# A change to a kernel

A Trainium2 kernel in raw Bass. Each change is traced through the code before it is run; then its result is given, and at the end why.

## The inputs

From the reference program:

~~~python
kernel_name = 'mk_seq_postln_d2_jaxref_r8_47fc44'
~~~

The reference program's inputs, by name, type and shape:

~~~text
L0_attn_hidden_states: float32 [4, 256, 256]
L0_attn_Wq: float32 [3072, 256]
L0_attn_Wk: float32 [3072, 256]
L0_attn_Wv: float32 [2048, 256]
L0_attn_Wo: float32 [256, 2048]
L0_ffn_W1: float32 [1024, 256]
L0_ffn_W2: float32 [256, 1024]
L0_ffn_W3: float32 [1024, 256]
L1_attn_norm1_w: float32 [256]
L1_attn_wq: float32 [256, 128]
L1_attn_wk: float32 [256, 128]
L1_attn_wv: float32 [256, 256]
L1_attn_w_ig: float32 [256, 8]
L1_attn_b_ig: float32 [8]
L1_attn_w_fg: float32 [256, 8]
L1_attn_b_fg: float32 [8]
L1_attn_w_og: float32 [256, 256]
L1_attn_mh_w: float32 [256]
L1_attn_w_out: float32 [256, 256]
L1_attn_norm2_w: float32 [256]
L1_attn_w_gate: float32 [256, 1024]
L1_attn_w_up: float32 [256, 1024]
L1_attn_w_down: float32 [1024, 256]
L1_ffn_w_gate: int8 [256, 1024]
L1_ffn_w_up: int8 [256, 1024]
L1_ffn_w_down: int8 [1024, 256]
L1_ffn_s_gate: float32 [1024]
L1_ffn_s_up: float32 [1024]
L1_ffn_s_down: float32 [256]
~~~

## The kernel

This version passes the check below. Parts that the changes do not touch are left out, as marked.

~~~python
import math
import numpy as np
import concourse.bass as bass
from concourse import mybir
from contextlib import ExitStack
F32 = mybir.dt.float32
F32R = mybir.dt.float32r
BF16 = mybir.dt.bfloat16
I8 = mybir.dt.int8
ACT = mybir.ActivationFunctionType
ALU = mybir.AluOpType
AX = mybir.AxisListType
P = 128
B, S, D = 4, 256, 256
TOK = B * S
KT = D // P
TT = S // P
H, DN, DR, DV = 16, 128, 64, 128
HG = 4
NG = H // HG
SLOTS = NG * B
PIECE = 512
GP = 10
RING = 5
FF = 1024
FT = FF // P
SCALE = 1.0 / math.sqrt(DN)
LN_EPS = 1e-5
def attention(nc, keep, x_tok, x_T, w_att, w_ffn0, w2_raw, rope, ident_d, had_d):
    xTh, xTl, WBh, WBl, xres, ident = (keep[k] for k in ("xTh", "xTl", "WBh", "WBl", "xres", "ident"))
    QKh, QKl = keep["QKh"], keep["QKl"]
    rope_f = keep["stage"][:, 0:4 * PIECE].rearrange("p (a n) -> p a n", n=PIECE)
    with ExitStack() as ctx:
        def sb(name, shape, dt):
            return ctx.enter_context(nc.sbuf_tensor(name, shape, dt))
        def pb(name, shape, dt=F32):
            return ctx.enter_context(nc.psum_tensor(name, shape, dt))
        def sem(name):
            return ctx.enter_context(nc.semaphore(name))
        Vh = sb("Vh", [P, 2, TT, PIECE], F32R)
        Vl = sb("Vl", [P, 2, TT, PIECE], F32R)
        Q2 = sb("Q2", [P, 2, HG, S], F32R)
        K2 = sb("K2", [P, 2, HG, S], F32R)
        K3 = sb("K3", [P, 2, HG, S], F32R)
        rot_h = sb("rot_h", [P, 2, 2, S], F32R)
        rot_l = sb("rot_l", [P, 2, 2, S], F32R)
        OTh = sb("OTh", [P, 2, HG, S], F32R)
        OTl = sb("OTl", [P, 2, HG, S], F32R)
        PTh = sb("PTh", [P, 2, TT, S], F32R)
        PTl = sb("PTl", [P, 2, TT, S], F32R)
        raw = sb("raw", [P, RING, PIECE], F32)
        WOh, WOl = sb("WOh", [P, 2, PIECE], F32R), sb("WOl", [P, 2, PIECE], F32R)
        w2t = sb("w2t", [P, FT, D], F32)
        x_raw = w2t[:, :, :].rearrange("p (b t) n -> p b t n", b=B)
        had = keep["stage"][:, 4 * PIECE + D:4 * PIECE + D + P]
        stats = sb("stats0", [P, B - 1, TT, 6], F32)
        mv = sb("mv0", [P, B - 1, TT, 2], F32)
        vare = sb("vare0", [P, B - 1, TT], F32)
        rstd = sb("rstd0", [P, B - 1, TT], F32)
        mhalf = sb("mhalf0", [P, TT], F32)
        tables = sb("tables", [P, 2, 2, S], F32)
        probs = sb("probs", [P, 2, TT, S], F32)
        rmax = sb("rmax", [P, 2, TT], F32)
        nmax = sb("nmax", [P, 2, TT], F32)
        rsum = sb("rsum", [P, 2, TT], F32)
        rinv = sb("rinv", [P, 2, TT], F32)
        scr_q = nc.dram_tensor("scr_q", (2, 4, 32, HG, S), F32).ap()
        scr_k = nc.dram_tensor("scr_k", (2, 4, 32, HG, S), F32).ap()
        SC = [pb(f"SC{i}", [P, TT, S]) for i in range(2)]
        PT = pb("PT", [P, TT, S])
        O = pb("O", [P, 2 * S])
        PJ = [pb(f"PJ{i}", [P, 2 * S]) for i in range(3)]
        OUT = pb("OUT", [P, TT, D])
        BANK = [0, 1, 2, 0, 1, 2, 0, 1]
        x_in = [sem(f"x_in{b}") for b in range(B)]
        tab_in = sem("tab_in")
        res_in = sem("res_in")
        x_hi = sem("x_hi")
        x_split = sem("x_split")
        raw_in = [sem(f"raw_in{i}") for i in range(RING)]
        w_hi = sem("w_hi")
        w_split = sem("w_split")
        piece_ready = sem("piece_ready")
        part_hi = sem("part_hi")
        part_split = sem("part_split")
        rope_t = sem("rope_t")
        rope_prod = sem("rope_prod")
        rope_sum = sem("rope_sum")
        rope_hi = sem("rope_hi")
        rope_lo = sem("rope_lo")
        spill_q = sem("spill_q")
        spill_k = sem("spill_k")
        stack_q = sem("stack_q")
        stack_k = sem("stack_k")
        scores_ready = sem("scores_ready")
        rmax_ready = sem("rmax_ready")
        nmax_ready = sem("nmax_ready")
        exp_ready = sem("exp_ready")
        rinv_ready = sem("rinv_ready")
        probs_ready = sem("probs_ready")
        pT_ready = sem("pT_ready")
        pT_hi = sem("pT_hi")
        pT_split = sem("pT_split")
        head_ready = sem("head_ready")
        oT_hi = sem("oT_hi")
        oT_split = sem("oT_split")
        out_ready = sem("out_ready")
        acc_done = sem("acc_done")
        w2_in = sem("w2_in")
        tiles_done = sem("tiles_done")
        tail_ready = sem("tail_ready")
        tail_hi = sem("tail_hi")
        had_split = sem("had_split")
        xt_split = sem("xt_split")
        mh_set = sem("mh_set")
        ln_stats = sem("ln_stats")
        ln_aggr = sem("ln_aggr")
        ln_var = sem("ln_var")
        rstd_ready = sem("rstd_ready")
        x_new = sem("x_new")
        def weights(i, hi):
            return (WBh if hi else WBl)[:, i, :] if i < 8 else (WOh if hi else WOl)[:, i - 8, :]
        place, spare, butterflies = list(range(FT)), FT, []
        for step in (1, 2, 4):
            for i in range(FT):
                if not i & step:
                    a, b = place[i], place[i + step]
                    butterflies += [(spare, a, b, ALU.add), (b, a, b, ALU.subtract)]
                    place[i], spare = spare, a
        EARLY_MAX = (0, 1, 2)
        ACC_STEP = 1
        TAIL = [(0, 1), (2,), (3, 4), (5,)]
        def w2_tile(i):
            return w2t[:, i, :] if i < FT else keep["stage"][:, 4 * PIECE:4 * PIECE + D]
        def w_down(hi, i):
            return (QKh if hi else QKl)[:, 0, i, :]
        def x_chunk(hi, c):
            return (xTh if hi else xTl)[:, :, c * S:(c + 1) * S]
        block = ctx.enter_context(nc.Block())
        @block.sync
        def _(sp):
            def spill(s, k, i):
                scr, spilled = ((scr_q, spill_q), (scr_k, spill_k))[i]
                for part, src, done in ((0, rot_h, rope_hi), (1, rot_l, rope_lo)):
                    sp.wait_ge(done, 2 * s + i + 1)
                    for half in range(2):
                        sp.dma_start(scr[k % 2, 2 * part + half].rearrange("p j n -> j p n"),
                                     src[:, i, half, :].bitcast(F32)).then_inc(spilled, 16)
            def fill(s, k):
                par = k % 2
                sp.wait_ge(piece_ready, 8 * s + 2)
                sp.wait_ge(spill_q, 64 * (s + 1))
                sp.dma_start(Q2[:, par, :, :].bitcast(F32),
                             scr_q[par].rearrange("r p j n -> (r p) j n")).then_inc(stack_q, 16)
                sp.wait_ge(spill_k, 64 * (s + 1))
                for dst, r in ((K2, 0), (K3, 2)):
                    for half in range(2):
                        sp.dma_start(dst[64 * half:64 * half + 64, par, :, :].bitcast(F32),
                                     scr_k[par, r:r + 2].rearrange("r p j n -> (r p) j n")).then_inc(stack_k, 16)
            def load_x(b):
                sp.dma_start(x_raw[:, b, :, :], x_T.rearrange("(t p) (b n) -> b p t n", p=P, b=B)[b]).then_inc(x_in[b], 16)
            def load_first(i):
                sp.dma_start(raw[:, i, :], w_att[0, :, i, :]).then_inc(raw_in[i], 16)
            load_x(0)
            load_first(0)
            load_first(1)
            sp.dma_start(tables[:, :, :, :], rope).then_inc(tab_in, 16)
            for i in range(2, RING):
                load_first(i)
            sp.dma_start(ident[:, :], ident_d).then_inc(tab_in, 16)
# ... lines 171 to 219 left out
        def _(pe):
# ... lines 221 to 284 left out
            def values(u, s, k, j, first):
                if j == 0:
                    pe.wait_ge(part_split, 6 * s + 6)
                pe.wait_ge(pT_split, u + 1)
                if not first:
                    pe.wait_ge(oT_split, u)
                heads = slice(j * DV, (j + 1) * DV)
                last = three(O[:, 0:S], [(Vh[:, k % 2, t, heads], Vl[:, k % 2, t, heads]) for t in range(TT)],
                             [(PTh[:, j % 2, t, :], PTl[:, j % 2, t, :]) for t in range(TT)])
                last.then_inc(head_ready, 1)
            def output(s, k, first):
                if k % 4 == 0:
                    pe.wait_ge(w_split, GP * ((s // 4 if isinstance(s, int) else group[0]) + 1))
                pe.wait_ge(oT_split, 4 * s + 4)
                if not first:
                    pe.wait_ge(acc_done, s)
                for t in range(TT):
                    rows = slice(t * P, (t + 1) * P)
                    last = three(OUT[:, t, :], [(OTh[:, k % 2, j, rows], OTl[:, k % 2, j, rows]) for j in range(HG)],
                                 [(WOh[:, j // 2, (j % 2) * D:(j % 2 + 1) * D],
                                   WOl[:, j // 2, (j % 2) * D:(j % 2 + 1) * D]) for j in range(HG)])
                last.then_inc(out_ready, 1)
            def tail(q):
                bank = PJ[q % 3]
                if q < 3:
                    pe.wait_ge(part_split, 6 * SLOTS)
                else:
                    pe.wait_ge(tail_hi, q - 2)
                if q < 4:
                    pe.wait_ge(w2_in, 32)
                    pe.wait_ge(tiles_done, len(butterflies))
                    for i in range(2):
                        last = pe.matmul(bank[:, i * D:(i + 1) * D], had, w2_tile(place[2 * q + i]),
                                         start=True, stop=True)
                else:
                    pe.wait_ge(x_new, q - 3)
                    for f in range(KT):
                        for t in range(TT):
                            last = pe.transpose(bank[:, f * S + t * P:f * S + (t + 1) * P],
                                                xres[:, TT * (q - 4) + t, f * P:(f + 1) * P], ident[:, :])
                last.then_inc(tail_ready, 1)
            BETWEEN = [([0, 1], [2]), ([3], [4]), ([5], [6]), ([7], [])]
            def emit(s, k):
                for j in range(HG):
                    u = 4 * s + j
                    scores(s, k, j)
                    if k < 15:
                        for p in BETWEEN[j][0]:
                            piece(s + 1, k + 1, p)
                    if k > 0 or j >= 1:
                        turn_probs(u - 1, (j - 1) % 4, first=(k == 0 and j == 1))
                    if k < 15:
                        for p in BETWEEN[j][1]:
                            piece(s + 1, k + 1, p)
                    if j == 3 and k > 0:
                        output(s - 1, k - 1, first=(k == 1))
                    if k > 0 or j >= 2:
                        back = (s, k) if j >= 2 else (s - 1, k - 1)
                        values(u - 2, *back, (j - 2) % 4, first=(k == 0 and j == 2))
                    if k == 15:
                        for q in TAIL[j]:
                            tail(q)
            group = [0]
            for p in range(8):
                piece(0, 0, p)
            for s in (0, 1):
                emit(s, s)
            with pe.Fori(0, NG - 1) as g:
                group[0] = g + 1
                for k in range(2, 6):
                    emit(4 * g + k, k)
            for s in (14, 15):
                emit(s, s)
            last_u = 4 * SLOTS - 1
            turn_probs(last_u, 3, False)
            values(last_u - 1, SLOTS - 1, 15, 2, False)
            values(last_u, SLOTS - 1, 15, 3, False)
            tail(6)
            output(SLOTS - 1, 15, False)
        ORDER = [([0, 1], [2]), ([3], [4]), ([5], [6]), ([7], [])]
        def part_dst(k, p, hi):
            if p < 6:
                return (QKh if hi else QKl)[:, k % 2, p - 2, :]
            return (Vh if hi else Vl)[:, k % 2, p - 6, :]
        def plan(text):
            return [(word[0], int(word[1:])) for word in text.split()]
        START_ACT = plan("x0 w0 w1 w2 w3 p0 w4 p2 w5 p1 w6 p3 w7 p4 p5 p6 x1 p7 w8 w9 x2 x3")
        START_DVE = plan("x0 w0 w1 p0 w2 w3 p1 w4 p2 w5 w6 p3 w7 p4 p5 p6 x1 p7 w8 w9 x2 x3")
        @block.scalar
        def _(act):
            def part(s, k, p):
                if p < 2:
                    act.wait_ge(rope_sum, 4 * s + 2 * p + 2)
                    if k > 0:
                        act.wait_ge(spill_k if p else spill_q, 64 * s)
                    act.activation(rot_h[:, p, :, :], rope_f[:, 2 + p, :], ACT.Copy).then_inc(rope_hi, 1)
                else:
                    act.wait_ge(piece_ready, 8 * s + p + 1)
                    act.activation(part_dst(k, p, True), PJ[BANK[p]][:, :], ACT.Copy).then_inc(part_hi, 1)
            def exps(u, j):
                act.wait_ge(nmax_ready, u + 1)
                for t in range(TT):
                    last = act.activation(probs[:, j % 2, t, :], SC[j % 2][:, t, :], ACT.Exp, scale=SCALE,
                                          bias=nmax[:, j % 2, t:t + 1], accum_out=rsum[:, j % 2, t:t + 1])
                last.then_inc(exp_ready, 1)
            def pT(u, j):
                act.wait_ge(pT_ready, u + 1)
                act.activation(PTh[:, j % 2, :, :], PT[:, :, :], ACT.Copy).then_inc(pT_hi, 1)
            def oT(u, k, j):
                act.wait_ge(head_ready, u + 1)
                act.activation(OTh[:, k % 2, j, :], O[:, 0:S], ACT.Copy).then_inc(oT_hi, 1)
            def weight_piece(i, g, free):
                act.wait_ge(*free)
                act.wait_ge(raw_in[i % RING], 32 * g + 16 * (i // RING + 1))
                act.activation(weights(i, True), raw[:, i % RING, :], ACT.Copy).then_inc(w_hi, 1)
            def tail(q):
                act.wait_ge(tail_ready, q + 1)
                if q < 4:
                    act.wait_ge(rope_lo, 2 * SLOTS)
                    act.activation(rope_f[:, q, :], PJ[q % 3][:, :], ACT.Copy)
                    act.activation(w_down(True, q), PJ[q % 3][:, :], ACT.Copy).then_inc(tail_hi, 1)
                else:
                    act.activation(x_chunk(True, q - 4), PJ[q % 3][:, :].rearrange("p (t n) -> p t n", t=KT),
                                   ACT.Copy).then_inc(tail_hi, 1)
            REPLACED = [(), (0, 1), (2, 3), (4, 5, 6, 7)]
            def emit(s, k, g):
                for j in range(HG):
# ... lines 412 to 415 left out
                    if k < 15:
                        for p in ORDER[j][0]:
# ... lines 418 to 421 left out
                    if k < 15:
# ... lines 423 to 426 left out
                        for p in ORDER[j][1]:
# ... lines 428 to 439 left out
            for what, i in START_ACT:
                if what == "x":
                    act.wait_ge(x_in[i], 16)
                    act.activation(x_chunk(True, i), x_raw[:, i, :, :], ACT.Copy).then_inc(x_hi, 1)
                elif what == "w":
                    act.wait_ge(raw_in[i % RING], 16 * (i // RING + 1))
                    act.activation(weights(i, True), raw[:, i % RING, :], ACT.Copy).then_inc(w_hi, 1)
# ... lines 447 to 461 left out
        def _(dve):
# ... lines 463 to 526 left out
            def emit(s, k):
                for j in range(HG):
# ... lines 529 to 531 left out
                    if k < 15:
                        for p in ORDER[j][0]:
# ... lines 534 to 541 left out
                    if k < 15:
                        for p in ORDER[j][1]:
# ... lines 544 to 647 left out
HM, DQ, DH = 8, 16, 32
# ... lines 649 to 656 left out
def layers(nc, keep, wl_d, wg_d, bg_d, cols_d, mask_d, wm_d, w8_d, sdown_d, out_d):
    xTh, xTl, WBh, WBl, xres, ident, stage, QKh, QKl = (
        keep[k] for k in ("xTh", "xTl", "WBh", "WBl", "xres", "ident", "stage", "QKh", "QKl"))
    with ExitStack() as ctx:
# ... lines 661 to 664 left out
        def sem(name):
            return ctx.enter_context(nc.semaphore(name))
# ... lines 667 to 687 left out
        ssq = sb("ssq", [P, TT])
# ... lines 689 to 691 left out
        xs = sb("xs", [P, TT, D])
# ... lines 693 to 712 left out
        names = """wl_in wg_in small_in consts_set wg_hi wg_split wl_hi wl_split int8_in int8_done wm_hi wm_split
# ... lines 714 to 717 left out
            st_ready e_ready c_ready pv_ready vt_ready back_ready taken abs_ready nn_ready n2_ready sq_ready sum_ready msq_ready
            hsc_ready hs_ready ho_ready hoT_ready hoT_hi hoT_split wo_ready x1_ready x1_mid""".split()
        s_ = {n: sem("l_" + n) for n in names}
# ... lines 721 to 751 left out
        def dve_apply(dve, k, c):
# ... lines 753 to 758 left out
            if k == 3:
# ... lines 760 to 762 left out
                dve.tensor_copy(xs[:, :, :], res_v[:, c, :, :]).then_inc(s_["xs_copied"], 1)
        def rms_src(k):
            return res_v if k == 1 else x1_v
        def act_ssq(act, k, c):
# ... lines 767 to 769 left out
            for t in range(TT):
                last = act.activation(xs[:, t, :], rms_src(k)[:, c, t, :], ACT.Square, accum_out=ssq[:, t:t + 1])
            last.then_inc(s_["ssq_ready"], 1)
        def pool_rms(pool, k, c):
# ... lines 774 to 776 left out
            pool.tensor_scalar(mse[:, :], ssq[:, :], 1.0 / D, RMS_EPS, ALU.mult, ALU.add).then_inc(s_["ms_ready"], 1)
            pool.wait_ge(s_["ms_ready"], m + 1)
            pool.tensor_tensor(rrms[:, :], mse[:, :], mhalf[:, 0:TT], ALU.pow).then_inc(s_["rms_ready"], 1)
        def dve_xs(dve, k, c):
            m = N_RMS[k] + c
            dve.wait_ge(s_["rms_ready"], m + 1)
            for t in range(TT):
                last = dve.tensor_scalar(xs[:, t, :], rms_src(k)[:, c, t, :], rrms[:, t:t + 1], None, ALU.mult)
            last.then_inc(s_["xs_ready"], 1)
        def pe_T(pe, k, c):
# ... lines 787 to 795 left out
            for f in range(KT):
                for t in range(TT):
                    src = xs[:, t, f * P:(f + 1) * P] if k else res_v[:, c, t, f * P:(f + 1) * P]
# ... lines 799 to 801 left out
        def act_hi(act, k, c):
# ... lines 803 to 806 left out
            if k in W_COL:
                for f in range(KT):
                    last = act.activation(xh_v[:, f, c, :], tb[:, f, :], ACT.Copy,
                                          scale=cols[:, W_COL[k] + f:W_COL[k] + f + 1])
            else:
                last = act.activation(xh_v[:, :, c, :], tb, ACT.Copy)
# ... lines 813 to 828 left out
        def w_up(kind, t, ht, which, hi=True):
            piece, at = 4 * t + ht // 2, (ht % 2) * 2 * P + which * P
            src = WI if kind == 2 else WBh if hi else WBl
            return src[:, piece, at:at + P]
        def w_down(kind, ht, hi=True):
            if kind == 2:
                return WI[:, FT + ht // 2, (ht % 2) * D:(ht % 2 + 1) * D]
            return (WDh if hi else WDl)[:, ht, :]
# ... lines 837 to 847 left out
        def ffn_pe(pe, kind, first_hook=None):
# ... lines 849 to 864 left out
            def down(c, ht, first):
# ... lines 866 to 868 left out
                if ht == 0 and not (first and kind == 0):
                    if kind == 2 and not first:
                        pe.wait_ge(s_["scaled"], c)
                    elif kind == 1 and first:
                        pe.wait_ge(s_["taken"], B)
# ... lines 874 to 901 left out
        def ffn_act(act, kind, first_hook=None):
# ... lines 903 to 909 left out
            def hi(c, ht):
                act.wait_ge(q["gated"], FT * c + ht + 1)
                act.activation(fh[:, ht, :], gb[:, ht % 2, 0:S], ACT.Copy).then_inc(q["f_hi"], 1)
            def step(c, ht, first):
                silu(c, ht, first)
                if ht:
                    hi(c, ht - 1)
                elif not first:
                    hi(c - 1, FT - 1)
# ... lines 919 to 922 left out
                    act_hi(act, k, c)
            chunks(act, kind, step, hook, first_hook)
            hi(B - 1, FT - 1)
        def add_out(dve, kind, c):
            q = ffn_sems[kind]
            dve.wait_ge(q["down"], FT * (c + 1))
            src = OUTS[:, :, 0:D]
            if kind == 1:
                dve.wait_ge(s_["x1_mid"], B)
            if kind == 2:
                dve.wait_ge(s_["x_added"], N_ADD[4] + c)
                dve.wait_ge(s_["xt_ready"], N_T[3] + B)
                dve.tensor_tensor(xs[:, :, :], src, sdown[:, :].rearrange("p (a d) -> p a d", a=1).broadcast_to([P, TT, D]),
                                  ALU.mult).then_inc(s_["scaled"], 1)
                dve.wait_ge(s_["scaled"], c + 1)
                src = xs[:, :, :]
            dve.tensor_tensor(res_v[:, c, :, :], src, res_v[:, c, :, :], ALU.add).then_inc(s_["x_added"], 1)
        def ffn_dve(dve, kind, first_hook=None):
            q = ffn_sems[kind]
            def gate(c, ht, first):
                dve.wait_ge(q["silu"], FT * c + ht + 1)
                if not (first and ht < 2):
                    dve.wait_ge(q["f_lo"], FT * c + ht - 1)
                u, y = UG[ht % 4][:, S:2 * S], gb[:, ht % 2, 0:S]
                if kind == 2:
                    dve.scalar_tensor_tensor(y, u, cols[:, C_SU + ht:C_SU + ht + 1], ga[:, ht % 2, 0:S],
                                             ALU.mult, ALU.mult).then_inc(q["gated"], 1)
                else:
                    dve.tensor_tensor(y, u, ga[:, ht % 2, 0:S], ALU.mult).then_inc(q["gated"], 1)
            def lo(c, ht):
                dve.wait_ge(q["f_hi"], FT * c + ht + 1)
                dve.tensor_tensor(fl[:, ht, :], gb[:, ht % 2, 0:S], fh[:, ht, :].bitcast(F32),
                                  ALU.subtract).then_inc(q["f_lo"], 1)
            def step(c, ht, first):
                gate(c, ht, first)
                if ht:
                    lo(c, ht - 1)
                elif not first:
# ... lines 961 to 966 stand in the diff
        gate_sums = (X[:, 0:S], OUTS[:, 1, 0:S])
        hraw_v = hraw[:, :, :].rearrange("p t (h n) -> p t h n", h=HM)
        def mlp_place(i, hi):
            if i < FT:
                return (WBh if hi else WBl)[:, i, :]
            at = slice(2 * (i - FT), 2 * (i - FT) + 2)
            return (WDh if hi else WDl)[:, at, :].rearrange("p a d -> p (a d)")
        KIND_OF = {1: 0, 3: 1, 4: 2}
        def dve_hook(dve, k, c, ht):
            if ht == 2 and k in KIND_OF:
                add_out(dve, KIND_OF[k], c)
            if ht == (4 if k == 4 else 2) and k != 2:
                dve_stats(dve, k, c)
            if ht == (6 if k == 4 else 3) and k != 2:
                dve_apply(dve, k, c)
            if ht == 4 and k in N_RMS:
                dve_xs(dve, k, c)
            if ht == T_STEP[k] + 1 and k != 4:
                dve_lo(dve, k, c)
        def ffn_pool(pool, kind, extra=None):
            def one(k, c):
                if k != 2:
                    pool_ln(pool, k, c)
                if k in N_RMS:
                    pool_rms(pool, k, c)
            if kind:
                one(BEFORE[kind], B - 1)
            with pool.Fori(1, B) as c:
                one(AFTER[kind], c - 1)
                if extra:
                    extra(c)
        block = ctx.enter_context(nc.Block())
        @block.sync
        def _(sp):
            sp.dma_start(cols[:, :], cols_d).then_inc(s_["small_in"], 16)
            sp.dma_start(bg[:, :], bg_d).then_inc(s_["small_in"], 16)
            sp.dma_start(mask[:, :], mask_d).then_inc(s_["small_in"], 16)
# ... lines 1004 to 1036 left out
        def _(pe):
# ... lines 1038 to 1100 left out
                pe.matmul(out[:, P:S], V1[:, c, 0, h, :], w[:, P:S], start=True, stop=False)
                pe.matmul(out[:, P:S], V1[:, c, 1, h, :], w[:, S:S + P], start=False,
                          stop=True).then_inc(s_["pv_ready"], 1)
            def back(c, pair):
                pe.wait_ge(s_["vt_ready"], HM // 2 * c + pair + 1)
                if c and pair == 0:
                    pe.wait_ge(s_["taken"], c)
                for t in range(TT):
                    last = pe.transpose(OUTS[:, t, pair * P:pair * P + PAIR], gt[0:PAIR, pair % 2, t * P:(t + 1) * P],
                                        ident[0:PAIR, 0:PAIR])
                last.then_inc(s_["back_ready"], 1)
            def heads_T(c):
                pe.wait_ge(s_["ho_ready"], c + 1)
                if c:
                    pe.wait_ge(s_["x1_ready"], c)
                else:
                    pe.wait_ge(s_["enm_ready"], 1)
                for f in range(KT):
                    for t in range(TT):
                        last = pe.transpose(X[:, f * S + t * P:f * S + (t + 1) * P], ho[:, t, f * P:(f + 1) * P],
                                            ident[:, :])
                last.then_inc(s_["hoT_ready"], 1)
            def project_out(c):
                pe.wait_ge(s_["hoT_split"], c + 1)
                if c == 0:
                    pe.wait_ge(s_["wl_split"], LP)
                for t in range(TT):
                    rows = slice(t * P, (t + 1) * P)
                    last = six(X[:, t * D:(t + 1) * D], [(hTh[:, f, rows], hTl[:, f, rows]) for f in range(KT)],
                               [(WLh[:, 4, f * D:(f + 1) * D], WLl[:, 4, f * D:(f + 1) * D]) for f in range(KT)])
                last.then_inc(s_["wo_ready"], 1)
            def heads(c):
                scores(c, 0)
                for h in range(HM):
                    if h + 1 < HM:
                        scores(c, h + 1)
                    values(c, h)
                    if h == 0 and c:
# ... lines 1139 to 1149 stand in the diff
                project_gates(c)
            pe_T(pe, 1, B - 1)
            project_gates(B - 1)
            for c in range(1, B):
                project(c)
            rows_T()
            for c in range(B):
                heads(c)
            def finish_heads(k, c, ht):
                if ht == 0:
                    back(3, 3)
                if ht == 2:
                    pe_T(pe, 2, 2)
                if ht == 4:
                    heads_T(3)
                if ht == 5:
                    project_out(3)
                if ht == 7:
                    pe_T(pe, 2, 3)
            ffn_pe(pe, 1, finish_heads)
            ffn_pe(pe, 2)
        @block.scalar
        def _(act):
            ffn_act(act, 0)
            act.wait_ge(s_["wg_in"], 16)
            act.activation(WGh, wg_f, ACT.Copy).then_inc(s_["wg_hi"], 1)
            def evac(c):
                act.wait_ge(s_["qk_ready"], 2 * c + 1)
                if c:
                    act.wait_ge(s_["qk_split"], 2 * c - 1)
                act.activation(q_hi, UG[0][:, :], ACT.Copy).then_inc(s_["qk_hi"], 1)
                act.wait_ge(s_["qk_ready"], 2 * c + 2)
                act.activation(stack(c, 1), UG[1][:, :], ACT.Copy,
                               scale=cols[:, C_SIGN:C_SIGN + 1]).then_inc(s_["qk_hi"], 1)
                for t in range(TT):
                    act.wait_ge(s_["v_taken"], 2 * c + t + 1)
                    act.activation(og_v[:, c, t, :], UG[2 + t][:, D:2 * D], ACT.Sigmoid).then_inc(s_["og_ready"], 1)
            def gates():
                act.wait_ge(s_["gates_ready"], B)
                act.wait_ge(s_["bgs_ready"], 1)
                for n in range(2):
                    last = act.activation(gt[:, n, :], gate_sums[n], ACT.Tanh, scale=1.0 / CAP,
                                          bias=bgs[:, n:n + 1])
                last.then_inc(s_["gates_tanh"], 1)
                act.wait_ge(s_["gates_tanh"], 1)
                act.activation(gt[:, 1, :], gt[:, 1, :], ACT.Exp, scale=-CAP).then_inc(s_["sp_step"], 1)
                act.wait_ge(s_["sp_step"], 1)
                act.activation(gt[:, 1, :], gt[:, 1, :], ACT.Ln, bias=1.0).then_inc(s_["sp_ready"], 1)
            def exp_nm():
                act.wait_ge(s_["gcol_ready"], 1)
                act.activation(enm[:, :, :], X[:, S:2 * S].rearrange("p (t h) -> p t h", t=TT),
                               ACT.Exp).then_inc(s_["enm_ready"], 1)
            def decay(c, h):
                if h % 4 == 0:
                    act.wait_ge(s_["masked"], 2 * c + h // 4 + 1)
                if c or h >= 2:
                    act.wait_ge(s_["c_ready"], HM * c + h - 1)
                e, a, at = ga[:, h % 2, :], A[c % 2], 32 * c + h
                act.activation(e[:, 0:S], a[:, h, 0:S], ACT.Exp, scale=-1.0, bias=gcol[:, 0, at:at + 1])
                act.activation(e[:, S:S + P], a[:, h, S:S + P], ACT.Exp, scale=-1.0,
                               bias=gcol[:, 1, at:at + 1]).then_inc(s_["e_ready"], 1)
            def take_pair(c, pair):
                act.wait_ge(s_["pv_ready"], HM * c + 2 * pair + 2)
                if c or pair >= 2:
                    act.wait_ge(s_["back_ready"], HM // 2 * c + pair - 1)
                for i in range(2):
                    last = act.activation(gt[64 * i:64 * i + DH + 1, pair % 2, :],
                                          UG[2 + pair % 2][0:DH + 1, i * S:(i + 1) * S], ACT.Copy)
                last.then_inc(s_["vt_ready"], 1)
            def take(c):
# ... lines 1220 to 1228 stand in the diff
                last.then_inc(s_["sq_ready"], 1)
            def hoT(c):
                act.wait_ge(s_["hoT_ready"], c + 1)
                if c:
                    act.wait_ge(s_["wo_ready"], c)
                for f in range(KT):
                    last = act.activation(hTh[:, f, :], X[:, f * S:(f + 1) * S], ACT.Copy,
                                          scale=cols[:, C_MH + f:C_MH + f + 1])
                last.then_inc(s_["hoT_hi"], 1)
            def mlp_hi(lo_, hi_):
                for i in range(lo_, hi_):
                    act.wait_ge(wm_in[i % RING], 16 * (i // RING + 1))
                    if i == 0:
                        act.wait_ge(ffn_sems[0]["down"], FT * B)
                    act.activation(mlp_place(i, True), raw[:, i % RING, :], ACT.Copy).then_inc(s_["wm_hi"], 1)
            act_ssq(act, 1, 3)
            evac(0)
            act_hi(act, 1, 3)
            mlp_hi(0, 2)
            gates()
            evac(1)
            mlp_hi(2, 4)
            evac(2)
            mlp_hi(4, 5)
            evac(3)
            exp_nm()
            for c in range(B):
                for h in range(HM):
                    decay(c, h)
                    if h == 0 and c:
# ... lines 1259 to 1278 stand in the diff
                if ht == 4:
                    hoT(3)
                if ht == 5:
                    act_ssq(act, 2, 3)
                if ht == 7:
                    act_hi(act, 2, 3)
            ffn_act(act, 1, finish_heads)
            ffn_act(act, 2)
        @block.vector
        def _(dve):
            dve.memset(ones[:, :], 1.0).then_inc(s_["consts_set"], 1)
            dve.memset(mhalf[:, :], -0.5).then_inc(s_["consts_set"], 1)
            dve.memset(V1[:, :, :, :, DH:DH + 1], 1.0).then_inc(s_["consts_set"], 1)
            ffn_dve(dve, 0)
            dve.wait_ge(s_["wg_hi"], 1)
            dve.tensor_tensor(WGl, wg_f, WGh.bitcast(F32), ALU.subtract).then_inc(s_["wg_split"], 1)
            dve.wait_ge(s_["small_in"], 64)
            dve.tensor_scalar(bgs[:, :], bg[:, :], 1.0 / CAP, None, ALU.mult).then_inc(s_["bgs_ready"], 1)
            def chain():
                dve.wait_ge(s_["sp_ready"], 1)
                dve.wait_ge(s_["consts_set"], 3)
                dve.tensor_tensor_scan(cumS[:, :], ones[:, :], gt[:, 1, :], 0.0, ALU.mult, ALU.add).then_inc(s_["cs_ready"], 1)
                dve.wait_ge(s_["cs_ready"], 1)
                dve.scalar_tensor_tensor(gr[:, :], gt[:, 0, :], CAP, cumS[:, :], ALU.mult, ALU.add).then_inc(s_["gr_ready"], 1)
                dve.wait_ge(s_["gr_ready"], 1)
                dve.tensor_tensor_scan(M[:, :], ones[:, :], gr[:, :], -BIG, ALU.mult, ALU.max).then_inc(s_["m_ready"], 1)
                dve.wait_ge(s_["m_ready"], 1)
                dve.tensor_tensor(nm[:, :], cumS[:, :], M[:, :], ALU.subtract).then_inc(s_["nm_ready"], 1)
            def split(c):
                dve.wait_ge(s_["qk_hi"], 2 * c + 1)
                dve.scalar_tensor_tensor(stack(c, 0), UG[0][:, :], cols[:, C_LO:C_LO + 1], q_hi.bitcast(F32),
                                         ALU.mult, ALU.subtract).then_inc(s_["qk_split"], 1)
                dve.wait_ge(s_["qk_hi"], 2 * c + 2)
                dve.scalar_tensor_tensor(stack(c, 2), UG[1][:, :], cols[:, C_SIGN:C_SIGN + 1],
                                         stack(c, 1).bitcast(F32), ALU.mult, ALU.subtract).then_inc(s_["qk_split"], 1)
                for t in range(TT):
                    dve.wait_ge(s_["vog_ready"], 2 * c + t + 1)
# ... lines 1316 to 1324 left out
            def norm_a(c):
                nn_v, sums = nn[:, :].rearrange("p (t h) -> p t h", t=TT), hraw_v[:, :, :, DH]
                dve.wait_ge(s_["taken"], c + 1)
# ... lines 1328 to 1338 left out
                                  op=ALU.add).then_inc(s_["sum_ready"], 1)
                dve.wait_ge(s_["sum_ready"], c + 1)
                dve.wait_ge(s_["n2_ready"], c + 1)
                dve.scalar_tensor_tensor(hv[:, :], msq[:, :], 1.0 / DH, n2[:, :], ALU.mult, ALU.add).then_inc(s_["msq_ready"], 1)
            def norm_b(c):
                dve.wait_ge(s_["hsc_ready"], c + 1)
                for t in range(TT):
                    sc = hsc[:, t * HM:(t + 1) * HM].rearrange("p (h n) -> p h n", n=1).broadcast_to([P, HM, DH])
                    last = dve.tensor_tensor(ho[:, t, :].rearrange("p (h n) -> p h n", h=HM), hraw_v[:, t, :, 0:DH], sc,
                                             ALU.mult)
                last.then_inc(s_["hs_ready"], 1)
                dve.wait_ge(s_["hs_ready"], c + 1)
                dve.wait_ge(s_["og_ready"], 2 * c + 2)
                dve.tensor_tensor(ho[:, :, :], ho[:, :, :], og_v[:, c, :, :], ALU.mult).then_inc(s_["ho_ready"], 1)
            def hoT(c):
                dve.wait_ge(s_["hoT_hi"], c + 1)
                for f in range(KT):
                    last = dve.scalar_tensor_tensor(hTl[:, f, :], X[:, f * S:(f + 1) * S], cols[:, C_MH + f:C_MH + f + 1],
                                                    hTh[:, f, :].bitcast(F32), ALU.mult, ALU.subtract)
                last.then_inc(s_["hoT_split"], 1)
            def add_heads(c):
                dve.wait_ge(s_["wo_ready"], c + 1)
                dve.tensor_tensor(x1_v[:, c, :, :], X[:, :].rearrange("p (t d) -> p t d", t=TT), res_v[:, c, :, :],
                                  ALU.add).then_inc(s_["x1_ready"], 1)
                dve.wait_ge(s_["x1_ready"], c + 1)
                dve.tensor_tensor(res_v[:, c, :, :], x1_v[:, c, :, :], res_v[:, c, :, :], ALU.add).then_inc(s_["x1_mid"], 1)
            add_out(dve, 0, 3)
            dve_stats(dve, 1, 3)
            dve_apply(dve, 1, 3)
            split(0)
            dve_xs(dve, 1, 3)
            dve_lo(dve, 1, 3)
            chain()
            split(1)
            split(2)
            split(3)
            dve.wait_ge(s_["rows_ready"], 1)
            dve.tensor_copy(gcol[:, :, :], X[:, 0:S].rearrange("p (t h) -> p t h", t=TT)).then_inc(s_["gcol_ready"], 1)
# ... lines 1377 to 1391 stand in the diff
            def finish_heads(k, c, ht):
                if ht == 0:
                    norm_a(3)
                if ht == 1:
                    dve_xs(dve, 2, 2)
                if ht == 2:
                    dve_lo(dve, 2, 2)
                if ht == 3:
                    norm_b(3)
                if ht == 4:
                    hoT(3)
                if ht == 5:
                    add_heads(3)
                if ht == 6:
                    dve_xs(dve, 2, 3)
                if ht == 7:
                    dve_lo(dve, 2, 3)
            ffn_dve(dve, 1, finish_heads)
            ffn_dve(dve, 2)
            add_out(dve, 2, 3)
            dve_stats(dve, 4, 3)
            dve_apply(dve, 4, 3)
        @block.gpsimd
        def _(pool):
            pool.wait_ge(s_["consts_set"], 3)
            def int8_pieces(c):
                pool.wait_ge(s_["st_ready"], HM * B)
                pool.wait_ge(s_["int8_in"], 16)
                for i in range(4):
                    pool.tensor_copy(WI[:, (c - 1) * 4 + i, :], raw8[:, (c - 1) * 4 + i, :]).then_inc(s_["int8_done"], 1)
            pool_ln(pool, 0, B - 1)
            pool.wait_ge(s_["wl_in"], 16)
            def split_wl(i):
                pool.tensor_copy(WLh[:, i, :], raw[:, i, :]).then_inc(s_["wl_hi"], 1)
                pool.wait_ge(s_["wl_hi"], i + 1)
                pool.tensor_tensor(WLl[:, i, :], raw[:, i, :], WLh[:, i, :].bitcast(F32), ALU.subtract).then_inc(s_["wl_split"], 1)
            for i in range(LP - 1):
                split_wl(i)
# ... lines 1430 to 1467 left out
def _layout(i):
# ... lines 1469 to 1474 left out
    for g in range(NG):
        rot = [W[H * DN:].reshape(H, 2, DR // 2, D)[HG * g:HG * g + HG, half].reshape(P, D)
               for W in (Wq, Wk) for half in range(2)]
        w_att[g, :, 0:2] = by_kt(np.concatenate(rot).T)
        for pair in range(2):
            h = HG * g + 2 * pair
            w_att[g, :, 2 + 2 * pair:4 + 2 * pair] = by_kt(
                np.concatenate([W[n * DN:(n + 1) * DN] for n in (h, h + 1) for W in (Wq, Wk)]).T)
        w_att[g, :, 6:8] = by_kt(Wv[g * PIECE:(g + 1) * PIECE].T)
        w_att[g, :, 8:10] = Wo[:, g * PIECE:(g + 1) * PIECE].T.reshape(2, 2, P, D).transpose(2, 0, 1, 3).reshape(P, 2, PIECE)
# ... lines 1485 to 1503 left out
    tab = np.tile(np.stack([np.cos(angle).T, np.sin(angle).T]), (1, HG, 1)).transpose(1, 0, 2)
# ... lines 1505 to 1509 left out
    return {
        "x_tok": x, "x_T": x.T, "w_att": w_att,
        "w_ffn0": gate_up(i["L0_ffn_W1"].T, i["L0_ffn_W3"].T), "w2_raw": down(i["L0_ffn_W2"].T),
        "rope": rope, "ident_d": np.eye(P, dtype=f), "had_d": had * f(1 / math.sqrt(FF)),
        "wl_d": wl, "wg_d": by_kt(np.concatenate([pad(L1["w_ig"], 96, WIDE), pad(L1["w_fg"], 96, WIDE)], 1)).reshape(P, -1),
        "bg_d": np.tile(pad(np.stack([L1["b_ig"], L1["b_fg"]]), 0, 32).T, (B, 1)),
        "cols_d": np.concatenate([v.reshape(-1, P).T for v in (L1["norm1_w"], L1["mh_w"], L1["norm2_w"], F1["s_gate"], F1["s_up"])]
# ... lines 1517 to 1547 left out
~~~

## The check

Each version is built for the chip and then run in the instruction-level simulator with its race detector on. The run must end, and the outputs must be finite and agree with the reference within bounds. A version can fail by a data race, a semaphore race, a deadlock, NaN or inf, wrong values, a read of memory that it has not written, or a refusal by the build. The simulator fills memory that was never written with NaN and refuses most reads of bytes that still belong to an earlier tile.

## Change 1, to the kernel above

~~~diff
--- before.py
+++ after.py
@@ -961,6 +961,9 @@
                     lo(c - 1, FT - 1)
             chunks(dve, kind, step, lambda k, c, ht: dve_hook(dve, k, c, ht), first_hook)
             lo(B - 1, FT - 1)
+        AT = dict(take=1, squares=2, norm_a=2, norm_b=5, heads_T=6, hoT_hi=6, hoT_lo=6, out=7,
+                  ssq=3, xs=3, T=4, hi=5)
+        MLP_PIECES = (3, 2, 2)
         def stack(c, i):
             return WI[:, 3 * c + i, :]
         heads_v = OUTS[:, :, :].rearrange("p t (h n) -> p t h n", h=HM)[:, :, :, 0:DH + 1]
@@ -1139,11 +1142,11 @@
                         back(c - 1, 3)
                     if h in (2, 4, 6):
                         back(c, h // 2 - 1)
-                    if h == 3 and c >= 2:
+                    if h == AT["T"] and c >= 2:
                         pe_T(pe, 2, c - 2)
-                    if h == 5 and c:
+                    if h == AT["heads_T"] and c:
                         heads_T(c - 1)
-                    if h == 7 and c:
+                    if h == AT["out"] and c:
                         project_out(c - 1)
             project(0)
             for c in range(B - 1):
@@ -1220,9 +1223,11 @@
                 act.wait_ge(s_["back_ready"], HM // 2 * (c + 1))
                 if c:
                     act.wait_ge(s_["ho_ready"], c)
+                act.activation(hraw_v, heads_v, ACT.Copy).then_inc(s_["taken"], 1)
+            def squares(c):
+                act.wait_ge(s_["taken"], c + 1)
+                if c:
                     act.wait_ge(s_["hoT_ready"], c)
-                act.activation(hraw_v, heads_v, ACT.Copy).then_inc(s_["taken"], 1)
-                act.wait_ge(s_["taken"], c + 1)
                 for t in range(TT):
                     last = act.activation(ho[:, t, :].rearrange("p (h n) -> p h n", h=HM),
                                           hraw_v[:, t, :, 0:DH], ACT.Square)
@@ -1259,20 +1264,24 @@
                         take_pair(c - 1, 3)
                     if h in (3, 5, 7):
                         take_pair(c, (h - 3) // 2)
-                    if h == 1 and c:
+                    if h == AT["take"] and c:
                         take(c - 1)
-                    if h == 1 and c >= 2:
+                    if h == AT["squares"] and c:
+                        squares(c - 1)
+                    if h == AT["ssq"] and c >= 2:
                         act_ssq(act, 2, c - 2)
-                    if h == 4 and c >= 2:
+                    if h == AT["hi"] and c >= 2:
                         act_hi(act, 2, c - 2)
-                    if h == 6 and c:
+                    if h == AT["hoT_hi"] and c:
                         hoT(c - 1)
-                if c < 3:
-                    mlp_hi([5, 8, 10][c], [8, 10, 12][c])
+                    if c < 3 and h >= 8 - MLP_PIECES[c]:
+                        i = 5 + sum(MLP_PIECES[:c]) + h - 8 + MLP_PIECES[c]
+                        mlp_hi(i, i + 1)
             take_pair(3, 3)
             def finish_heads(k, c, ht):
                 if ht == 0:
                     take(3)
+                    squares(3)
                     act_ssq(act, 2, 2)
                 if ht == 2:
                     act_hi(act, 2, 2)
@@ -1377,15 +1386,15 @@
             for c in range(B):
                 for h in range(HM):
                     weigh(c, h)
-                    if h == 1 and c:
+                    if h == AT["norm_a"] and c:
                         norm_a(c - 1)
-                    if h == 2 and c >= 2:
+                    if h == AT["xs"] and c >= 2:
                         dve_xs(dve, 2, c - 2)
-                    if h == 4 and c >= 2:
+                    if h == AT["hi"] and c >= 2:
                         dve_lo(dve, 2, c - 2)
-                    if h == 4 and c:
+                    if h == AT["norm_b"] and c:
                         norm_b(c - 1)
-                    if h == 6 and c:
+                    if h == AT["hoT_lo"] and c:
                         hoT(c - 1)
                 if c:
                     add_heads(c - 1)
~~~

### Trace

1. The hunks in order.
- Hunk 1 adds the table `AT` and `MLP_PIECES = (3, 2, 2)`; it touches no buffer.
- Hunk 2 (PE, `heads`) moves `pe_T(pe, 2, c - 2)` from h 3 to 4, `heads_T(c - 1)` from h 5 to 6, and keeps `project_out(c - 1)` at 7. Touched, among others: `xs`, `ho`, PSUM `X`, `hoT_ready`, `wo_ready`.
- Hunk 3 (ACT) cuts `take` into `take` (`heads_v` in `OUTS` to `hraw_v`, inc `taken`) and `squares` (`hraw_v` to `ho`, inc `sq_ready`); the `hoT_ready` wait moves to `squares`.
- Hunk 4 (ACT loop) has take at 1, squares at 2, ssq at 3, hi at 5, hoT at 6. The MLP pieces go one by one into the last head steps; `finish_heads` gains `squares(3)`.
- Hunk 5 (DVE loop) has norm_a at 2, xs at 3, lo at 5, norm_b at 5, hoT at 6.

2. The constants. `i = 5 + sum(MLP_PIECES[:c]) + h - 8 + MLP_PIECES[c]`. For c = 0, h = 5, 6, 7 gives i = 5, 6, 7. For c = 1, h = 6, 7 gives 8, 9. For c = 2, h = 6, 7 gives 10, 11. The old ranges were 5..8, 8..10 and 10..12, so the same pieces are converted, in the same order. c = 3 is excluded by `c < 3`.

3. Does the split of `take` expose `ho` or `hraw`? `take(c)` still waits `ho_ready >= c`. `norm_b(c - 1)` raises that semaphore in its last multiply, and its reads of `hraw_v` are complete before `hs_ready`, on which that multiply waits. `hraw` is therefore free. `squares(c)` writes `ho`, which `heads_T(c - 1)` reads on PE; its wait `hoT_ready >= c` covers the read. The read of `hraw_v` on ACT is covered by `act.wait_ge(s_["taken"], c + 1)`. The split itself closes. In `finish_heads`, `squares(3)` follows `take(3)` at once, as the old body did.

4. DVE `norm_a(c - 1)` at h = 2 needs `taken >= c` (ACT h 1). It presumably needs `sq_ready` as well (ACT h 2), but the lines with that wait are left out. ACT reaches h = 2 after `decay(c, 2)`, which waits `c_ready >= 8c + 1`, the output of `weigh(c, 0)`. DVE has already issued that. No cycle appears here.

5. ssq at ACT h 3, `dve_xs` at DVE h 3, `pe_T` at PE h 4, `act_hi` and `dve_lo` at h 5. On PE at h = 4, `back(c, 1)` comes first and waits `vt_ready >= 4c + 2`. That is `take_pair(c, 1)`, at ACT h 5. Does ACT need the `pe_T` before then? At h 5 ACT runs `decay(c, 5)` and `take_pair(c, 1)`, and only afterwards `act_hi`, by the printed order of the ifs. `take_pair(c, 1)` waits `pv_ready >= 8c + 4`, from `values(c, 3)`, already issued on PE at h 3. So PE passes `back(c, 1)`, then runs `pe_T`, and `act_hi` follows. This closes.

6. The same test for `heads_T`, now at h = 6. The PE order at h = 6 is `scores(c, 7)`, `values(c, 6)`, then
`if h in (2, 4, 6): back(c, h // 2 - 1)`, which is `back(c, 2)`, then
`if h == AT["heads_T"] and c: heads_T(c - 1)`.
`back(c, 2)` begins with `pe.wait_ge(s_["vt_ready"], HM // 2 * c + pair + 1)`, value 4c + 3. In the old placement `heads_T(c - 1)` at h = 5 stood before this wait.

7. Who raises `vt_ready` to 4c + 3? `take_pair` ends with `last.then_inc(s_["vt_ready"], 1)`, once per call. For c = 1 on ACT: chunk 0 calls pairs 0, 1, 2 at h = 3, 5, 7 (count 3); chunk 1 at h = 0 calls `take_pair(0, 3)` (4); h = 3 calls `take_pair(1, 0)` (5); h = 5 calls `take_pair(1, 1)` (6). The seventh is `take_pair(1, 2)`, at h = 7, since `(7 - 3) // 2 = 2`.

8. Can ACT reach h = 7? At h = 6 it runs `decay(1, 6)` and then `if h == AT["hoT_hi"] and c: hoT(c - 1)`. `hoT(0)` begins with `act.wait_ge(s_["hoT_ready"], 1)`. The printed increment of `hoT_ready` is the last transpose of `heads_T(0)`. That call stands on PE behind `back(1, 2)`, which waits `vt_ready >= 7`, while the count is 6. ACT runs its stream in order, so `take_pair(1, 2)` stays behind `hoT(0)`.

The cycle: PE `back(1, 2)` needs ACT `take_pair(1, 2)`; that stands behind ACT `hoT(0)`; that needs PE `heads_T(0)`; that stands behind PE `back(1, 2)`. Nothing about timing can break it.

9. Could the run stop earlier or fail otherwise before c = 1, h = 6? In c = 0 the `and c` guards skip every moved call except the MLP pieces. `mlp_hi` waits `wm_in` for DMA loads. The refills of that ring are left out, but the pieces keep their order. In c = 1, take, squares and norm_a pass by steps 3 and 4. The c >= 2 calls do not occur.

10. DVE at c = 1: `norm_b(0)` at h 5 waits `hsc_ready` from the pool. Its lines are left out, but the relative order of norm_a, xs, lo, norm_b and hoT on DVE is unchanged. DVE then stops in its own `hoT(0)` at h 6, on `hoT_hi >= 1`, which ACT never raises. No extra partner of the cycle is needed.

11. Weighing. The `take` split, the MLP spread and the shift of `pe_T` close on printed waits. The shift of `heads_T` from 5 to 6 puts it after `back(c, 2)`, while ACT keeps `hoT` at 6, before `take_pair(c, 2)` at 7. That gives a circular wait on every schedule, met first in chunk 1 at h = 6. The forecast is a deadlock between PE and ACT, with `vt_ready` at 6 of 7 and `hoT_ready` at 0 of 1.

Verdict before the run: it deadlocks (chance of passing: 2 in 100).

### Result

The version deadlocked.

~~~text
DeadlockException: Deadlock detected!
simulate(): machine quiescent with 18 timeline(s) still parked — deadlock:
  core 0 I-4346: parked on SemWait { wait: SyncWait { sync_type: semaphore, id: 202, ant_name: Some("l_e_ready"), wait_mode: sem_ge_imm, wait_value: Some(16), wait_reg: None }, receive_overhead_ns: 0 }
  core 0 I-5147: parked on SemWait { wait: SyncWait { sync_type: semaphore, id: 205, ant_name: Some("l_vt_ready"), wait_mode: sem_ge_imm, wait_value: Some(7), wait_reg: None }, receive_overhead_ns: 29 }
  core 0 I-6413: parked on SemWait { wait: SyncWait { sync_type: semaphore, id: 217, ant_name: Some("l_hoT_ready"), wait_mode: sem_ge_imm, wait_value: Some(1), wait_reg: None }, receive_overhead_ns: 8 }
  core 0 I-7146: parked on SemWait { wait: SyncWait { sync_type: semaphore, id: 218, ant_name: Some("l_hoT_hi"), wait_mode: sem_ge_imm, wait_value: Some(1), wait_reg: None }, receive_overhead_ns: 7 }
[cut]
~~~

## Trying a fix

Step 8 found this cycle: `l_vt_ready` at 7 is PE in `back(1, 2)`, `l_hoT_ready` at 1 is ACT in `hoT(0)`. DVE's `l_hoT_hi` wait follows; `l_e_ready` at 16 needs `decay(1, 7)`. The message is cut. ACT must run `take_pair(c, 2)` before `hoT(c - 1)`.

~~~diff
--- before.py
+++ after.py
@@ -962,5 +962,5 @@
             chunks(dve, kind, step, lambda k, c, ht: dve_hook(dve, k, c, ht), first_hook)
             lo(B - 1, FT - 1)
-        AT = dict(take=1, squares=2, norm_a=2, norm_b=5, heads_T=6, hoT_hi=6, hoT_lo=6, out=7,
+        AT = dict(take=1, squares=2, norm_a=2, norm_b=5, heads_T=6, hoT_hi=7, hoT_lo=7, out=7,
                   ssq=3, xs=3, T=4, hi=5)
         MLP_PIECES = (3, 2, 2)
~~~

At h = 7 ACT runs `take_pair(c, 2)` before `hoT(c - 1)`; its `pv_ready` count comes from `values(c, 5)`, already issued. PE then passes `back(c, 2)` and runs `heads_T`. DVE issues `weigh(c, 7)` before its `hoT`, so PE's `values(c, 7)` is fed before `project_out`. The remaining risk is a left-out wait, such as the ring refill behind `mlp_hi(8, 9)` or the buffer of `pe_T`, first exercised in later chunks. Passing is likely. Chance of passing: 85 in 100.

The patched version passed the check.

The pass confirms that `hoT` after `take_pair(c, 2)` opens the cycle with `heads_T=6` kept; it was not run on a chip. "ACT must run `take_pair(c, 2)` before `hoT(c - 1)`" is too strong: the first kernel had the opposite order and passed, with `heads_T` at h = 5. The patch cures the fault, giving up `hoT` at h = 6; no run tested whether `hoT_lo=7` is needed. The body of `weigh` and the first lines of `values` are left out, so what the try says of `values(c, 7)` rests on the pass. `mlp_hi(8, 9)` runs in chunk 1 itself, at h = 6, not in a later chunk.

## Why change 1 failed

The deciding rule is in the code: each stream meets its waits in order. The first kernel was protected by `heads_T` at h = 5, ahead of `back(c, 2)`, so ACT's `hoT` at h = 6 could finish. The Trainium skill's page on debugging hangs lists unsatisfiable semaphore waits as a cause, so a chip would likely hang too (not run).

The trace in hindsight. Steps 6 to 8 decided it, and the values that they give for the two waits, 7 and 1, stand in the message; the counts reached, 6 and 0, are not printed there. Step 10's claim that DVE stops on `hoT_hi` is confirmed by the parked wait. The trace does not mention the wait on `l_e_ready`, a consequence of the same stop.

Step 4 rests on "presumably" for `sq_ready`, and steps 9 and 10 note the left-out refill lines and pool lines. The failing run reached chunk 1, so none of these stopped it earlier. Step 11 is wrong that the MLP spread and the shift of `pe_T` close on printed waits: the ring refills and the opening lines of `pe_T`, `act_ssq` and `act_hi` are left out. The patched version keeps the split of `take` and `squares`, the spread of the MLP pieces and the shift of `pe_T`, and its pass supports that they close, the chunks from c = 2 on included.

To carry over. When calls are moved between steps of hand-interleaved engine loops, list for each step the order of waits on every engine involved, including calls that did not move, and check that no wait stands ahead of a call that must run before that wait's count can be raised.
